# A change to a kernel

A Trainium2 kernel in raw Bass. Each change is traced through the code before it is run; then its result is given, and at the end why.

## The inputs

The reference program's inputs, by name, type and shape:

~~~text
L0_attn_a_x: float32 [2, 512, 256]
L0_attn_a_w_qkv: float32 [5120, 256]
L0_attn_a_w_o: float32 [256, 2048]
L0_attn_a_q_norm_w: float32 [128]
L0_attn_a_q_norm_b: float32 [128]
L0_attn_a_k_norm_w: float32 [128]
L0_attn_a_k_norm_b: float32 [128]
L0_attn_b_Wq: bfloat16 [256, 256]
L0_attn_b_bq: bfloat16 [256]
L0_attn_b_Wk: bfloat16 [256, 64]
L0_attn_b_bk: bfloat16 [64]
L0_attn_b_Wv: bfloat16 [256, 64]
L0_attn_b_bv: bfloat16 [64]
L0_attn_b_Wo: bfloat16 [256, 256]
L0_ffn_router_w: float32 [64, 256]
L0_ffn_router_bias: float32 [64]
L0_ffn_gate_w: float32 [64, 64, 256]
L0_ffn_up_w: float32 [64, 64, 256]
L0_ffn_down_w: float32 [64, 256, 64]
L0_ffn_sh_gate_w: float32 [2, 256, 256]
L0_ffn_sh_up_w: float32 [2, 256, 256]
L0_ffn_sh_down_w: float32 [2, 256, 256]
~~~

## The kernel

This version passes the check below. Parts that the changes do not touch are left out, as marked.

~~~python
from contextlib import ExitStack
import numpy as np
import concourse.bass as bass
from concourse import mybir
F32 = mybir.dt.float32
BF16 = mybir.dt.bfloat16
U32 = mybir.dt.uint32
ACT = mybir.ActivationFunctionType
ALU = mybir.AluOpType
AX = mybir.AxisListType.X
ds = bass.ds
P = 128
B, S, D = 2, 512, 256
N = B * S
NT = N // P
ST = S // P
KT = D // P
LN_EPS, HEAD_EPS = 1e-5, 1e-6
H, KV, HD = 16, 4, 128
REP = H // KV
# ... lines 21 to 23 left out
BH, BKV, BD = 16, 4, 16
BCOLS = (BH + 2 * BKV) * BD
SPLITS = 8
E, TOPK, F, CAP, SF = 64, 4, 64, 32, 512
SLOTS = E * CAP
EG = P // CAP
GROUPS = E // EG
LOW = 16300
ROUTE = 46
FT = SF // P
FAR = 4096.0
SCORE_AT = [2 * S - P, 2 * S, S, 0]
TURNED_AT = [0, S, 2 * S, 2 * S - P]
# ... lines 37 to 43 stand in the diff
        def sem(name):
            return ctx.enter_context(nc.semaphore(name))
        ps = ctx.enter_context(nc.psum_tensor("ps", [P, 8, 512], F32))
        wide = ps[:, 4:7, :].rearrange("p a b -> p (a b)")
        x = sb("x_res", [P, NT, D])
        xn = sb("xn", [P, NT, D])
        xnT = sb("xnT", [P, KT, N])
        ident = sb("ident", [P, P])
        identb = sb("identb", [P, P], BF16)
# ... lines 53 to 63 left out
        oT = sb("oT", [P, H, B, S], F32, in_a)
        wq = sb("w_qkv_a", [P, 2, KT, COLS], F32, in_a)
        wg = sb("w_gate", [P, KT, QC], F32, in_a)
# ... lines 67 to 113 left out
        xgT = turn[:, 0:2 * D].rearrange("p (a k s) -> p a k s", a=2, k=KT)
# ... lines 115 to 136 left out
        PAIR = 2 * (QW + KW)
        bt1, bt2, brot, br1 = [bflat[:, i * PAIR:(i + 1) * PAIR] for i in range(4)]
        bp1, bp2, bp3 = [bflat[:, 4 * PAIR + i * PAIR // 2:4 * PAIR + (i + 1) * PAIR // 2].bitcast(BF16) for i in range(3)]
        bqkv = bflat[:, 11 * PAIR // 2:11 * PAIR // 2 + ST * BCOLS].rearrange("p (n c) -> p n c", c=BCOLS)
        boT = xn[:].rearrange("p n d -> p (n d)").rearrange("p (k s) -> p k s", s=S)
        sb("low_area", [P, LOW])
        wd = sb("w_down", [P, E // 2, D])
        wsg = sb("w_sgate", [P, KT, SF])
        wsu = sb("w_sup", [P, KT, SF])
        wsd = sb("w_sdown", [P, FT, D])
        wr = sb("w_router", [P, KT, E])
        rbias = sb("rbias", [P, E])
        iota = sb("iota", [P, E])
        near = sb("near", [P, CAP])
        nought = sb("nought", [P, 2 * GROUPS], BF16)
        number = sb("number", [P, NT, 2], BF16)
        parity = sb("parity", [P, 2])
        tri = sb("tri", [P, P], BF16)
        ones = sb("ones", [P, P], BF16)
        wgu = sb("w_gateup", [P, KT, E, 2 * F])
        wb = sb("w_bqkv", [P, KT, BCOLS])
        wob = sb("w_bo", [P, BKV, D])
        bb = sb("b_bias", [P, BCOLS], BF16)
        bcos = sb("b_cos", [P, ST, 2, BD])
        bsin = sb("b_sin", [P, ST, 2, BD])
# ... lines 162 to 175 left out
        xnT_ready = sem("xnT_ready")
# ... lines 177 to 202 left out
        oT_done = sem("oT_done")
        wo_mm = sem("wo_mm")
        x_added = sem("x_added")
        stored = sem("stored")
        ld_sh = sem("ld_sh")
        ld_gu = sem("ld_gu")
        ld_dn = sem("ld_dn")
# ... lines 210 to 226 left out
        sd_mm = sem("sd_mm")
        sd_add = sem("sd_add")
# ... lines 229 to 241 left out
        ld_b = sem("ld_b")
        ld_bw = sem("ld_bw")
        bv_zero = sem("bv_zero")
        b_mm = sem("b_mm")
# ... lines 246 to 265 left out
        b_wo = sem("b_wo")
        TILES, HEADS = 2 * KV * ST, 2 * KV * REP
        LAST = HEADS + LAG + 1
# ... lines 269 to 300 left out
        def _(sp):
            sp.dma_start(x[:, 0:ST, :], t["x"][0].rearrange("(n p) d -> p n d", p=P)).then_inc(ld_x[0], 16)
            sp.dma_start(x[:, ST:NT, :], t["x"][1].rearrange("(n p) d -> p n d", p=P)).then_inc(ld_x[1], 16)
            sp.dma_start(ident[:], t["ident"]).then_inc(ld_const, 16)
            sp.dma_start(cosf[:], t["cosf"]).then_inc(ld_const, 16)
            sp.dma_start(sinf[:], t["sinf"]).then_inc(ld_const, 16)
            sp.dma_start(nvec[:], t["nvec"]).then_inc(ld_const, 16)
            sp.dma_start(identb[:], t["identb"]).then_inc(ld_const, 16)
            sp.dma_start(maskb[:], t["maskb"]).then_inc(ld_const, 16)
            for g in range(KV):
                if g >= 2:
                    sp.wait_ge(kv_mm, 8 * (g - 1))
                sp.dma_start(wq[:, g % 2], t["w_qkv"][g]).then_inc(ld_wq[g % 2], 16)
                if g >= 2:
                    sp.wait_ge(gate_mm, 8 * (g - 1))
                if g != 1:
                    sp.dma_start(wg[:], t["w_gate"][max(g - 1, 0)]).then_inc(ld_wg, 16)
                if g == 1:
# ... lines 319 to 337 stand in the diff
                    for g in range(GROUPS):
                        sp.wait_ge(xg_in[g], l * 16)
                sp.dma_start(xn_dram.rearrange("(n p) d -> p n d", p=P), xn[:]).then_inc(xn_out, 16)
# ... lines 341 to 353 stand in the diff
        def _(pool):
            pool.memset(half[:], -0.5).then_inc(half_ready, 1)
            pool.wait_ge(half_ready, 1)
            def ln_power(r, b):
                pool.wait_ge(ln_var, 2 * r + b + 1)
                at = slice(b * ST, (b + 1) * ST)
                pool.tensor_tensor(ln_rs[:, at], ln_ve[:, at], half[:, at], ALU.pow).then_inc(ln_rstd, 1)
            for b in range(B):
# ... lines 362 to 378 left out
            def small_heads():
                pool.memset(bv[:], 0.0).then_inc(bv_zero, 1)
                pool.wait_ge(ld_b, 3 * 16)
                for q in range(NT // 2):
                    pool.wait_ge(b_qkv, q + 1)
                    if q > 0:
                        pool.wait_ge(b_rot, q)
                    for n in range(2):
                        for c, (at, w) in enumerate(((0, QW), (QW, KW))):
                            heads = lambda v: v.rearrange("p (h d) -> p h d", d=BD)
                            tile = (q % 2) * 2 + n
                            pool.tensor_tensor(heads(bt1[:, 2 * at + n * w:2 * at + (n + 1) * w]), heads(bqkv[:, tile, at:at + w]),
                                               bcos[:, tile, c:c + 1].broadcast_to([P, w // BD, BD]), ALU.mult).then_inc(b_cosp, 1)
            def experts(l):
                def hidden(c):
                    pool.wait_ge(sh_act, l * 8 + c + 1)
                    pool.wait_ge(sh_up, l * 8 + c + 1)
                    at = hsh[:, c % FT, (c // FT) * S:(c // FT + 1) * S]
# ... lines 397 to 403 stand in the diff
                for c in range(8):
                    hidden(c)
                pool.wait_ge(tokens_ready, l + 1)
                pool.wait_ge(xn_out, (l + 1) * 16)
                pool.wait_ge(sh_h, (l + 1) * 8)
                for g in range(GROUPS):
                    pool.indirect_dma_start(
                        out=xg[:, g], out_offset=None, in_=xn_dram,
                        in_offset=bass.IndirectOffsetOnAxis(ap=token_of[:, g:g + 1], axis=0),
                        bounds_check=N - 1, oob_is_err=False).then_inc(xg_in[g], 16)
                for i in range(2):
                    pool.wait_ge(y_out[i], (l + 1) * GROUPS // 2 * 16)
                pool.wait_ge(slots_ready, l + 1)
                for n in range(NT):
                    if n >= 2 or l > 0:
                        pool.wait_ge(x_added, 2 * l * NT + NT + n - 1)
                    for j in range(TOPK):
                        pool.indirect_dma_start(
# ... lines 422 to 435 stand in the diff
                for c in range(NT // 2):
                    act.wait_ge(xn_turned, r * NT + 2 * c + 2)
                    nc.scalar.copy(xnT[:, :, c * 2 * P:(c + 1) * 2 * P].rearrange("p k (n q) -> p n k q", n=2),
                                   ps[:, TURN_AT[r] + c, :].rearrange("p (n k q) -> p n k q", n=2, k=KT)).then_inc(xnT_ready, 1)
            xnT_copies(0)
            for c in range(2):
                act.wait_ge(tab_turned, c + 1)
                nc.scalar.copy(biasT[:, c], ps[:, 4 + c, :]).then_inc(tab_ready, 1)
            def step(s, r, i=None):
# ... lines 445 to 453 left out
                if r >= LAG + 1:
                    act.wait_ge(gate_mm, s - LAG)
                    if r >= LAG + 3:
                        act.wait_ge(oT_done, s - LAG - 2)
                    nc.scalar.activation(gate[:, (r - LAG - 1) % 2], ps[:, 2, :], ACT.Tanh, scale=0.5).then_inc(gate_done, 1)
                if LAG <= r < LAST - 1:
# ... lines 460 to 462 left out
                    for bank, tiles in enumerate(IN_BANK):
                        act.wait_ge(max_done, (s - LAG) * NB + bank + 1)
                        for i4 in tiles:
                            at = SCORE_AT[i4]
                            op = nc.scalar.activation(probs[:, at:at + (i4 + 1) * P], wide[:, at:at + (i4 + 1) * P],
# ... lines 468 to 481 left out
            def small_heads():
                xnT_copies(2)
                act.wait_ge(bv_zero, 1)
                def step(s, r, i=None):
                    if r < BH:
                        if r >= 2:
                            act.wait_ge(b_pturned, s - 1)
                        kp = r % 2
                        banks = bank_set(r)
                        for bank, tiles in enumerate(IN_BANK):
                            act.wait_ge(b_max, s * NB + bank + 1)
                            for i4 in tiles:
                                at = SCORE_AT[i4]
                                op = nc.scalar.activation(bp[:, kp, at:at + (i4 + 1) * P], banks[:, at:at + (i4 + 1) * P],
                                                          ACT.Exp, bias=negmax[:, kp, i4:i4 + 1],
                                                          accum_out=sums[:, kp, i4:i4 + 1])
                            op.then_inc(b_exp, 1)
                    if 1 <= r <= BH:
                        act.wait_ge(b_pturned, s)
                        banks = bank_set(r - 1)
                        for a, z in ((0, S), (S, 2 * S), (2 * S, WIDE)):
                            nc.scalar.copy(bpT[:, (r - 1) % 4, a:z], banks[:, a:z]).then_inc(b_pT, 1)
                    if r >= 5 and (r - 2) % 4 == 3:
                        g = key_head(r - 5, i)
                        act.wait_ge(b_pv, g + (b * BKV + 1))
                        dst = boT[:, g] if i is None else boT[:, ds(g, 1)].rearrange("p a b -> p (a b)")
                        nc.scalar.copy(dst, ps[:, 3, :]).then_inc(b_oT, 1)
                for b in range(B):
                    for q in range(2 * b, 2 * b + 2):
                        act.wait_ge(b_qkv, q + 1)
                        n = (q % 2) * 2
                        nc.scalar.copy(bv[:, n:n + 2, :, 0:BD], bqkv[:, n:n + 2, QW + KW:]
                                       .rearrange("p n (h d) -> p n h d", d=BD)).then_inc(b_v, 1)
                    for n in range(ST):
                        act.wait_ge(b_turned, b * ST + n + 1)
                        banks = TURN_BANKS[n % 2]
                        for c in range(2):
                            nc.scalar.copy(bqT[:, 8 * c:8 * c + 8, n * P:(n + 1) * P],
                                           ps[:, banks[c], :].bitcast(BF16).rearrange("p (h q) -> p h q", q=P)).then_inc(b_qkT, 1)
                        nc.scalar.copy(bkT[:, :, n * P:(n + 1) * P],
                                       ps[:, banks[2], 0:2 * P].bitcast(BF16).rearrange("p (h q) -> p h q", q=P)).then_inc(b_qkT, 1)
                    small_steps(act, b, step)
            def experts(l):
                xnT_copies(2 * l + 1)
                act.wait_ge(shifted, l + 1)
                nc.scalar.activation(ex[:], lg[:], ACT.Exp).then_inc(ex_done, 1)
                for c in range(8):
                    act.wait_ge(sh_mm, (l * 8 + c + 1) * 2 - 1)
                    nc.scalar.activation(hsh[:, c % FT, (c // FT) * S:(c // FT + 1) * S], ps[:, c % 2, :],
                                         ACT.Silu).then_inc(sh_act, 1)
                    act.wait_ge(sh_mm, (l * 8 + c + 1) * 2)
                    if l > 0 and c == 0:
                        act.wait_ge(x_added, (2 * l + 1) * NT)
                    nc.scalar.copy(hup[:, c], ps[:, 2 + c % 2, :]).then_inc(sh_up, 1)
                for it in range(GROUPS + 2):
                    if it < GROUPS:
                        g, u = it, l * GROUPS + it
                        act.wait_ge(xg_turned, u + 1)
                        nc.scalar.copy(xgT[:, g % 2].rearrange("p k s -> p (k s)"),
                                       ps[:, g % 2, 0:KT * P]).then_inc(xgT_done, 1)
                    if 1 <= it <= GROUPS:
                        g, u = it - 1, l * GROUPS + it - 1
                        act.wait_ge(gu_mm, u + 1)
                        if g >= 2:
                            act.wait_ge(hg_done, 2 * u - 2)
                        nc.scalar.activation(gact[:, g % 2], ps[:, 2 + g % 2, 0:F], ACT.Silu).then_inc(gact_done, 1)
                    if it >= 2:
# ... lines 549 to 560 stand in the diff
                if r > 0:
                    dve.wait_ge(x_added, (r - 1) * NT + n + 1)
                dve.bn_stats(ln_st[:, n], x[:, n]).then_inc(ln_stats, 1)
            def ln_moments(r, b):
                for n in range(b * ST, (b + 1) * ST):
                    dve.wait_ge(ln_stats, r * NT + n + 1)
                    dve.bn_aggr(ln_mv[:, n], ln_st[:, n]).then_inc(ln_aggr, 1)
                dve.wait_ge(ln_aggr, r * NT + (b + 1) * ST)
                at = slice(b * ST, (b + 1) * ST)
                dve.tensor_scalar(ln_ve[:, at], ln_mv[:, at, 1], LN_EPS, None, ALU.add).then_inc(ln_var, 1)
            def ln_apply(r, b):
                dve.wait_ge(ln_rstd, 2 * r + b + 1)
                for n in range(b * ST, (b + 1) * ST):
                    dve.tensor_scalar(xn[:, n], x[:, n], ln_mv[:, n, 0:1], ln_rs[:, n:n + 1], ALU.subtract,
                                      ALU.mult).then_inc(xn_ready, 1)
            def ln_behind(r, n):
                ln_tile(r, n)
                if n % ST == ST - 1:
                    ln_moments(r, n // ST)
                if n == NT - 2 or n == NT - 1:
                    ln_apply(r, n - (NT - 2))
            for b in range(B):
                dve.wait_ge(ld_x[b], 16)
                for n in range(b * ST, (b + 1) * ST):
                    ln_tile(0, n)
                ln_moments(0, b)
            for b in range(B):
                ln_apply(0, b)
# ... lines 589 to 601 left out
                if c == 1:
                    dve.wait_ge(tab_turned, 1)
                ta, tb = [gate[:, n].rearrange("p (n d) -> p n d", d=HD) for n in range(2)]
                dve.tensor_tensor(halves(ta), halves(cosf[:]), over_tiles(b), ALU.mult).then_inc(tab_step, 1)
                dve.tensor_tensor(halves(tb), halves(sinf[:]), over_tiles(b, True), ALU.mult).then_inc(tab_step, 1)
                done += 4
                dve.wait_ge(tab_step, done)
                dve.tensor_tensor(ta, ta, tb, ALU.add).then_inc(tab_step, 1)
                done += 1
# ... lines 611 to 618 stand in the diff
                    n = (r - 1) % ST
                    dve.wait_ge(norm_done, s * J)
                    if r >= 2:
                        dve.wait_ge(qk_turned, s - 1)
                    swapped = lambda a: a.rearrange("p h (a b) -> p h a b", a=2)[:, :, ::-1, :]
                    plain = lambda a: a.rearrange("p h (a b) -> p h a b", a=2)
                    dve.tensor_tensor(plain(mb[:, 0:REP]), swapped(nq[:, 0:REP]),
                                      plain(rotB[:, 0, n:n + 1]).broadcast_to([P, REP, 2, HD // 2]), ALU.mult).then_inc(rotB_done, 1)
                    dve.tensor_tensor(plain(mb[:, REP:J]), swapped(nq[:, REP:J]), plain(rotB[:, 1, n:n + 1]),
# ... lines 628 to 665 left out
                if LAG <= r < LAST - 1:
                    kp = (r - LAG) % 2
                    for bank, tiles in enumerate(IN_BANK):
                        dve.wait_ge(s_mm, (s - LAG) * NB + bank + 1)
                        for i4 in tiles:
                            at = SCORE_AT[i4]
                            op = dve.tensor_reduce(negmax[:, kp, i4:i4 + 1], wide[:, at:at + (i4 + 1) * P], AX,
# ... lines 673 to 676 left out
                if LAG <= r < LAST - 1:
# ... lines 678 to 682 left out
                    for i4 in range(ST):
                        at = SCORE_AT[i4]
                        dve.tensor_scalar(probs[:, at:at + (i4 + 1) * P], probs[:, at:at + (i4 + 1) * P],
                                          rinv[:, i4:i4 + 1], 0.5, ALU.mult, ALU.mult).then_inc(p_normed, 1)
                if r >= LAG + 1:
# ... lines 688 to 693 left out
                    dve.scalar_tensor_tensor(out=dst, in0=gate[:, k % 2], scalar=1.0, in1=ps[:, 7, :], op0=ALU.add,
                                             op1=ALU.mult).then_inc(oT_done, 1)
# ... lines 696 to 706 left out
            def small_heads():
                dve.wait_ge(ld_b, 3 * 16)
                def step(s, r, i=None):
                    if r < BH:
                        banks = bank_set(r)
                        for bank, tiles in enumerate(IN_BANK):
                            dve.wait_ge(b_s, s * NB + bank + 1)
                            for i4 in tiles:
                                at = SCORE_AT[i4]
                                op = dve.tensor_reduce(negmax[:, r % 2, i4:i4 + 1], banks[:, at:at + (i4 + 1) * P], AX,
                                                       ALU.max, negate=True)
                            op.then_inc(b_max, 1)
                    if r < BH:
# ... lines 720 to 725 left out
                        for i4 in range(ST):
                            at = SCORE_AT[i4]
                            dve.tensor_scalar(bp[:, kp, at:at + (i4 + 1) * P], bp[:, kp, at:at + (i4 + 1) * P],
                                              rinv[:, i4:i4 + 1], None, ALU.mult).then_inc(b_norm, 1)
                    if r % 4 == 3:
                        g = key_head(r, i)
                        dve.wait_ge(b_v, 2 * b + 2)
                        if r > 3 or b > 0:
                            dve.wait_ge(b_pv, g + b * BKV)
                        src = bv[:, :, g] if i is None else bv[:, :, ds(g, 1)].rearrange("p a b c -> p a (b c)")
                        dve.tensor_copy(bvc[:], src).then_inc(b_vc, 1)
                for b in range(B):
                    for q in range(2 * b, 2 * b + 2):
                        dve.wait_ge(b_mm, 2 * q + 2)
# ... lines 740 to 746 stand in the diff
                        if q > 0:
                            dve.wait_ge(b_rot, q)
                        for n in range(2):
                            for c, (at, w) in enumerate(((0, QW), (QW, KW))):
                                heads = lambda v: v.rearrange("p (h u d) -> p h u d", u=2, d=BD // 2)
                                tile = (q % 2) * 2 + n
                                dve.tensor_tensor(heads(bt2[:, 2 * at + n * w:2 * at + (n + 1) * w]),
                                                  heads(bqkv[:, tile, at:at + w])[:, :, ::-1],
                                                  bsin[:, tile, c:c + 1].rearrange("p o (u d) -> p o u d", u=2)
# ... lines 756 to 776 left out
                                dve.wait_ge(b_parts, q + 1)
                            qv = v[:, 0:2 * QW].rearrange("p (h d) -> p h d", d=BD).unsqueeze(2)
                            kv = v[:, 2 * QW:].rearrange("p (h d) -> p h d", d=BD).unsqueeze(2)
                            dve.tensor_copy(bqs[:].rearrange("p n h c d -> p (n h) c d")[:, :, 3 * part:3 * part + w],
                                            qv.broadcast_to([P, 2 * BH, w, BD])).then_inc(b_stack, 1)
                            dve.tensor_copy(bks[:].rearrange("p n h c d -> p (n h) c d")[:, :, part::3],
                                            kv.broadcast_to([P, 2 * BKV, w, BD])).then_inc(b_stack, 1)
                    small_steps(dve, b, step)
                    for n in range(ST):
# ... lines 786 to 799 stand in the diff
                    nonlocal done
                    done += 1
                    op.then_inc(route, 1)
                def linked():
                    dve.wait_ge(route, done)
                over_e = lambda a: a.unsqueeze(2).broadcast_to([P, NT, E])
                bank = ps[:, 4, :].rearrange("p (n e) -> p n e", e=E)
                dve.wait_ge(r_mm, l + 1)
                link(dve.tensor_reduce(rmax[:], bank, AX, ALU.max))
                if l == 0:
                    dve.wait_ge(ld_sh, 12 * 16)
                link(dve.tensor_tensor(lb[:], bank, rbias[:].unsqueeze(1).broadcast_to([P, NT, E]), ALU.add))
# ... lines 812 to 821 left out
                link(dve.tensor_tensor(hot[:], iota[:].unsqueeze(1).unsqueeze(1).broadcast_to([P, TOPK, NT, E]),
# ... lines 823 to 839 left out
                for n in range(NT):
                    if n >= 3:
                        dve.wait_ge(mark_used, l * NT + n - 2)
                    dve.tensor_tensor(mark[n % 3], count[:, n].unsqueeze(2).broadcast_to([P, E, CAP]),
                                      near[:].unsqueeze(1).broadcast_to([P, E, CAP]), ALU.is_equal).then_inc(marked, 1)
# ... lines 845 to 850 left out
                for it in range(1, GROUPS + 3):
                    if it <= GROUPS:
# ... lines 853 to 856 left out
                        for c in range(2):
                            dve.scalar_tensor_tensor(out=hg[:, g % 2, c], in0=gact[:, g % 2], scalar=parity[:, c:c + 1],
# ... lines 859 to 890 left out
                for n in range(NT):
                    dve.wait_ge(sd_mm, l * NT + n + 1)
                    dve.tensor_tensor(x[:, n], x[:, n], ps[:, n % 2, 0:D], ALU.add).then_inc(sd_add, 1)
                    dve.wait_ge(rows_in[n % 2], (l * NT // 2 + n // 2 + 1) * TOPK * 16)
                    dve.wait_ge(sd_add, l * NT + n + 1)
                    for j in range(TOPK):
                        if j > 0:
                            dve.wait_ge(mixed, (l * NT + n) * (TOPK - 1) + j)
# ... lines 899 to 912 stand in the diff
                for n in range(b * ST, (b + 1) * ST):
                    pe.wait_ge(xn_ready, r * NT + n + 1)
                    for k in range(KT):
                        at = (n % 2 * KT + k) * P
                        mm = pe.transpose(ps[:, TURN_AT[r] + n // 2, at:at + P], xn[:, n, k * P:(k + 1) * P], ident[:])
                    mm.then_inc(xn_turned, 1)
            pe.wait_ge(ld_const, 6 * 16)
            for b in range(B):
                turn_xn(0, b)
# ... lines 922 to 926 left out
            pe.wait_ge(xnT_ready, NT // 2)
            pe.wait_ge(tab_ready, 2)
            def project(dst, s, r, i, a, b):
                st, n = (r // ST) % 2, r % ST
                col = st * S + n * P
                for k in range(KT):
# ... lines 933 to 936 left out
                    mm = pe.matmul(dst, xnT[:, k, col:col + P], w, start=(k == 0), stop=(k == KT - 1))
                return mm
            def project_out(n):
                if n == 0:
                    pe.wait_ge(ld_wo, 16)
                    pe.wait_ge(oT_done, HEADS - REP)
                if n == ST:
                    pe.wait_ge(oT_done, HEADS)
                if n >= len(OUT_BANK):
                    pe.wait_ge(x_added, n - len(OUT_BANK) + 1)
# ... lines 947 to 949 left out
                mm.then_inc(wo_mm, 1)
            def step(s, r, i=None):
# ... lines 952 to 954 left out
                if LAG <= r < LAST - 1:
# ... lines 956 to 961 left out
                    for bank, tiles in enumerate(IN_BANK):
                        if r >= LAG + 1:
                            pe.wait_ge(pT_done, (s - LAG - 1) * 3 + bank + 1)
                        for i4 in tiles:
                            at = SCORE_AT[i4]
                            pe.matmul(wide[:, at:at + (i4 + 1) * P], qT[:, st, h, i4 * P:(i4 + 1) * P],
                                      kT[:, st, 0:(i4 + 1) * P], start=True, stop=False)
                            mm = pe.matmul(wide[:, at + i4 * P:at + (i4 + 1) * P], identb[:], maskb[:], start=False,
                                           stop=True)
                        mm.then_inc(s_mm, 1)
                if r >= LAG + 1:
# ... lines 973 to 976 left out
                    if r >= LAG + 2:
                        pe.wait_ge(oT_done, s - LAG - 1)
# ... lines 979 to 1025 left out
                if LAG <= r < LAST - 1:
                    pe.wait_ge(p_normed, (s - LAG + 1) * ST)
                    for i4 in range(ST):
                        for j in range(i4 + 1):
                            src = SCORE_AT[i4] + j * P
                            at = TURNED_AT[j] + (i4 - j) * P
                            mm = pe.transpose(wide[:, at:at + P], probs[:, src:src + P], ident[:])
# ... lines 1033 to 1037 left out
                        pe.wait_ge(ld_wg, 16 * (g + 1))
                    if r <= TILES:
                        pe.wait_ge(qkT_done, 2 * s)
                    if r >= LAG + 1:
                        pe.wait_ge(gate_done, s - LAG)
                    for c in range(KT):
                        mm = pe.matmul(ps[:, 2, :], wg[:, c, h * HD:(h + 1) * HD], xnT[:, c, st * S:(st + 1) * S],
                                       start=(c == 0), stop=(c == KT - 1))
                    mm.then_inc(gate_mm, 1)
# ... lines 1047 to 1060 stand in the diff
                        for bank, tiles in enumerate(IN_BANK):
                            if r >= 2:
                                pe.wait_ge(b_pT, (s - 2) * 3 + bank + 1)
                            for i4 in tiles:
                                at = SCORE_AT[i4]
                                if i is None:
                                    q, k = bqT[:, r, i4 * P:(i4 + 1) * P], bkT[:, r // 4, 0:(i4 + 1) * P]
                                else:
                                    q = bqT[:, ds(i * 4 + r, 1), i4 * P:(i4 + 1) * P].rearrange("p a b -> p (a b)")
                                    k = bkT[:, ds(i + r // 4, 1), 0:(i4 + 1) * P].rearrange("p a b -> p (a b)")
                                pe.matmul(banks[:, at:at + (i4 + 1) * P], q, k, start=True, stop=False)
                                mm = pe.matmul(banks[:, at + i4 * P:at + (i4 + 1) * P], identb[:], maskb[:], start=False, stop=True)
                            mm.then_inc(b_s, 1)
                    if r >= 5 and (r - 2) % 4 == 3:
# ... lines 1075 to 1079 left out
                        for j in range(ST):
                            for h in range(4):
                                at, w = TURNED_AT[j], S - j * P
                                mm = pe.matmul(ps[h * 32:(h + 1) * 32, 3, j * P:S], bvc[:, j], bpT[:, h, at:at + w],
                                               start=(j == 0), stop=(j == ST - 1))
                        mm.then_inc(b_pv, 1)
                    if 1 <= r <= BH:
                        pe.wait_ge(b_norm, s * ST)
                        banks = bank_set(r - 1)
                        for i4 in range(ST):
                            for j in range(i4 + 1):
                                src = SCORE_AT[i4] + j * P
                                at = TURNED_AT[j] + (i4 - j) * P
                                mm = pe.transpose(banks[:, at:at + P], bp[:, (r - 1) % 2, src:src + P], ident[:])
                        mm.then_inc(b_pturned, 1)
# ... lines 1095 to 1106 stand in the diff
                        pe.wait_ge(b_stack, 6 * (m // 2 + 1))
                        if n >= 2:
                            pe.wait_ge(b_qkT, 3 * (m - 1))
                        for h in range(BH):
                            pe.transpose(ps[:, banks[h // 8], :].bitcast(BF16)[:, (h % 8) * P:(h % 8 + 1) * P],
                                         bqs[:, n % 2, h].rearrange("p a b -> p (a b)"), identb[:])
                        for h in range(BKV):
                            mm = pe.transpose(ps[:, banks[2], :].bitcast(BF16)[:, h * P:(h + 1) * P],
                                              bks[:, n % 2, h].rearrange("p a b -> p (a b)"), identb[:])
# ... lines 1116 to 1119 left out
                    for n in range(ST):
                        if n >= 2:
                            pe.wait_ge(x_added, 2 * NT + b * ST + n - 1)
# ... lines 1123 to 1125 left out
                        mm.then_inc(b_wo, 1)
            def experts(l):
                if l > 0:
                    for b in range(B):
                        turn_xn(3, b)
                pe.wait_ge(xnT_ready, (2 * l + 2) * NT // 2)
                if l == 0:
                    pe.wait_ge(ld_sh, 12 * 16)
                for n in range(NT):
                    for k in range(KT):
                        mm = pe.matmul(ps[:, 4, n * E:(n + 1) * E], xnT[:, k, n * P:(n + 1) * P], wr[:, k],
                                       start=(k == 0), stop=(k == KT - 1))
                mm.then_inc(r_mm, 1)
                tile = 0
                for c in range(8):
                    if c == 3:
                        pe.wait_ge(chosen_done, l + 1)
                        pe.matmul(ps[:, 5, :], tri[:], chosen[:].rearrange("p n e -> p (n e)"), start=True, stop=False)
                        for d in range(1, NT):
                            mm = pe.matmul(ps[:, 5, d * E:], ones[:], chosen[:, 0:NT - d].rearrange("p n e -> p (n e)"),
# ... lines 1146 to 1149 left out
                    for bank, w in ((c % 2, wsg), (2 + c % 2, wsu)):
                        for k in range(KT):
                            mm = pe.matmul(ps[:, bank, :], w[:, k, (c % FT) * P:(c % FT + 1) * P],
                                           xnT[:, k, (c // FT) * S:(c // FT + 1) * S], start=(k == 0), stop=(k == KT - 1))
                        mm.then_inc(sh_mm, 1)
                    while tile < MARKED_BY[c]:
                        pe.wait_ge(marked, l * NT + tile + 1)
                        if tile == 0:
                            pe.matmul(ps[:, 4, 0:2 * GROUPS], identb[:], nought[:], start=True, stop=False)
                        for g in range(GROUPS):
                            mm = pe.matmul(ps[:, 4, 2 * g:2 * g + 2], mark[tile % 3][:, g * EG:(g + 1) * EG, :].rearrange("p e c -> p (e c)"),
                                           number[:, tile], start=False, stop=(tile == NT - 1 and g == GROUPS - 1))
                        mm.then_inc(mark_used, 1)
                        tile += 1
                if l == 0:
                    pe.wait_ge(ld_gu, 16)
                    pe.wait_ge(ld_dn, 16)
                pe.wait_ge(sh_up, (l + 1) * 8)
                pe.wait_ge(tokens_ready, l + 1)
                for it in range(GROUPS + 3):
                    if it < GROUPS:
                        g = it
                        pe.wait_ge(xg_in[g], (l + 1) * 16)
                        for k in range(KT):
                            mm = pe.transpose(ps[:, g % 2, k * P:(k + 1) * P], xg[:, g, k * P:(k + 1) * P], ident[:])
                        mm.then_inc(xg_turned, 1)
                    if 1 <= it <= GROUPS:
# ... lines 1177 to 1180 left out
                        for k in range(KT):
                            for e in range(EG):
                                mm = pe.matmul(ps[e * CAP:(e + 1) * CAP, 2 + g % 2, 0:2 * F], xgT[:, g % 2, k, e * CAP:(e + 1) * CAP],
                                               wgu[:, k, g * EG + e], start=(k == 0), stop=(k == KT - 1))
# ... lines 1185 to 1191 left out
                    if it >= 3:
# ... lines 1193 to 1196 left out
                        for e in range(EG):
                            mm = pe.matmul(ps[e * CAP:(e + 1) * CAP, 6 + g % 2, 0:D], hgT[:, g % 2, e * CAP:(e + 1) * CAP],
                                           wd[:, (g * EG + e) // 2], start=True, stop=True)
                        mm.then_inc(dn_mm, 1)
                pe.wait_ge(sh_h, (l + 1) * 8)
                for n in range(NT):
                    if n >= 2:
                        pe.wait_ge(sd_add, l * NT + n - 1)
                    for f in range(FT):
# ... lines 1206 to 1217 stand in the diff
    ang = np.outer(np.arange(S, dtype=f), inv).astype(f)
    c, s = np.cos(ang).astype(f), np.sin(ang).astype(f)
    by_tile = lambda a: np.ascontiguousarray(a.reshape(ST, P, -1).transpose(1, 0, 2))
    bf = mybir.dt.np(BF16)
    mask = np.where(np.arange(P)[None, :] > np.arange(P)[:, None], f(-3e38), f(0))
    row = np.arange(P)
    inv = f(1) / (f(1e6) ** (np.arange(BD // 2, dtype=f) / f(BD // 2)))
    ang = np.outer(np.arange(S, dtype=f), inv).astype(f)
    bc, bs = np.cos(ang).astype(f), np.sin(ang).astype(f)
    for_both = lambda a: np.stack([by_tile(a * f(BD ** -0.5)), by_tile(a)], 2)
    return {
        "b_cos": for_both(np.concatenate([bc, bc], 1)),
        "b_sin": for_both(np.concatenate([-bs, bs], 1)),
        "iota": np.tile(np.arange(E, dtype=f), (P, 1)),
        "nought": np.zeros((P, 2 * GROUPS)).astype(bf),
        "near": np.tile(np.arange(CAP, dtype=f) - f(FAR), (P, 1)),
        "number": np.stack([np.tile(np.arange(NT), (P, 1)), np.tile(row[:, None], (1, NT))], 2).astype(f).astype(bf),
        "parity": np.stack([row // CAP % 2 == 0, row // CAP % 2 == 1], 1).astype(f),
        "tri": (row[:, None] < row[None, :]).astype(bf),
        "ones": np.ones((P, P)).astype(bf),
# ... lines 1238 to 1243 left out
def laid_out(i):
# ... lines 1245 to 1254 left out
    shared = lambda a: a.reshape(SF, KT, P).transpose(2, 1, 0)
# ... lines 1256 to 1258 left out
    return {
        "w_bqkv": np.concatenate(bw[0:3], 1).reshape(KT, P, BCOLS).transpose(1, 0, 2),
        "b_bias": rows(np.concatenate(bw[3:6])),
        "w_bo": wo_b.transpose(1, 0, 2),
        "w_sgate": shared(g("sh_gate_w")),
        "w_sup": shared(g("sh_up_w")),
        "w_sdown": g("sh_down_w").transpose(0, 2, 1).reshape(FT, P, D).transpose(1, 0, 2),
        "w_router": g("router_w").reshape(E, KT, P).transpose(2, 1, 0),
        "rbias": rows(g("router_bias")),
        "w_gateup": np.concatenate([g("gate_w"), g("up_w")], 1).reshape(E, 2 * F, KT, P).transpose(3, 2, 0, 1),
        "w_down": g("down_w").transpose(0, 2, 1).reshape(E // 2, P, D).transpose(1, 0, 2),
        "x": np.asarray(i["L0_attn_a_x"]),
        "w_qkv": w.reshape(KV, COLS, KT, P).transpose(0, 3, 2, 1),
        "w_gate": gate.reshape(KV, QC, KT, P).transpose(0, 3, 2, 1),
# ... lines 1273 to 1275 left out
def kernel(**inputs):
# ... lines 1277 to 1281 left out
    out = nc.dram_tensor("out_x", (B, S, D), F32, kind="ExternalOutput").ap()
    program(nc, t, out)
    got = run_bass_kernel_spmd(nc, [{f"in_{n}": a for n, a in arrays.items()}], core_ids=[0])
    return got.results[0]["out_x"]
~~~

## The check

Each version is built for the chip and then run in the instruction-level simulator with its race detector on. The run must end, and the outputs must be finite and agree with the reference within bounds. A version can fail by a data race, a semaphore race, a deadlock, NaN or inf, wrong values, a read of memory that it has not written, or a refusal by the build. The simulator fills memory that was never written with NaN and refuses most reads of bytes that still belong to an earlier tile. The race detector takes semaphore waits and drains, with what follows from them, as order. Queue order serves between TensorE's matmuls and transposes, except in the row-tile case below; on another engine it does not order a compute instruction's write after an earlier compute instruction's read, whatever the distance. It also counts as data races, when nothing orders them, two engines on one PSUM bank and 32-partition quadrant, reads included; two matmuls from different row tiles of one tiling mode into one bank and quadrant; and two Pool instructions in which different Q7 cores both read or both write the same 16 partitions, the cores being counted from each operand's start partition. A wait on an engine's compute instruction covers its earlier compute instructions. Most reads of SBUF or PSUM bytes last written under another tensor's name are refused, padding included.

## Change 1, to the kernel above

~~~diff
--- before.py
+++ after.py
@@ -37,7 +37,7 @@
 WIDE = 2 * S + 2 * P
 IN_BANK = [[3], [2, 0], [1]]
 NB = len(IN_BANK)
-def program(nc, t, out, upto=4):
+def program(nc, t, out):
     with ExitStack() as ctx:
         def sb(name, shape, dt=F32, stack=ctx):
             return stack.enter_context(nc.sbuf_tensor(name, shape, dt))
@@ -319,19 +319,15 @@
                     sp.dma_start(wo[:], t["w_o"]).then_inc(ld_wo, 16)
             sp.wait_ge(gate_mm, 8 * (KV - 1))
             sp.dma_start(wg[:], t["w_gate"][KV - 1]).then_inc(ld_wg, 16)
-            if upto >= 2:
-                sp.wait_ge(oT_done, HEADS)
-                for tile, name in ((wsg, "w_sgate"), (wsu, "w_sup"), (wsd, "w_sdown"), (wr, "w_router"),
-                                   (rbias, "rbias"), (iota, "iota"), (near, "near"), (number, "number"), (nought, "nought"), (parity, "parity"), (tri, "tri"), (ones, "ones")):
-                    sp.dma_start(tile[:], t[name]).then_inc(ld_sh, 16)
-                sp.dma_start(wgu[:], t["w_gateup"]).then_inc(ld_gu, 16)
-                sp.wait_ge(wo_mm, NT)
-                sp.dma_start(wd[:], t["w_down"]).then_inc(ld_dn, 16)
-            if upto >= 3:
-                for tile, name in ((bb, "b_bias"), (bcos, "b_cos"), (bsin, "b_sin")):
-                    sp.dma_start(tile[:], t[name]).then_inc(ld_b, 16)
-            def small_heads():
-                pass
+            sp.wait_ge(oT_done, HEADS)
+            for tile, name in ((wsg, "w_sgate"), (wsu, "w_sup"), (wsd, "w_sdown"), (wr, "w_router"),
+                               (rbias, "rbias"), (iota, "iota"), (near, "near"), (number, "number"), (nought, "nought"), (parity, "parity"), (tri, "tri"), (ones, "ones")):
+                sp.dma_start(tile[:], t[name]).then_inc(ld_sh, 16)
+            sp.dma_start(wgu[:], t["w_gateup"]).then_inc(ld_gu, 16)
+            sp.wait_ge(wo_mm, NT)
+            sp.dma_start(wd[:], t["w_down"]).then_inc(ld_dn, 16)
+            for tile, name in ((bb, "b_bias"), (bcos, "b_cos"), (bsin, "b_sin")):
+                sp.dma_start(tile[:], t[name]).then_inc(ld_b, 16)
             def experts(l):
                 sp.wait_ge(xn_ready, (2 * l + 2) * NT)
                 if l > 0:
@@ -341,13 +337,9 @@
                 for g in range(GROUPS):
                     sp.wait_ge(yg_done, l * GROUPS + g + 1)
                     sp.dma_start(y_dram[g * P:(g + 1) * P, :], yg[:, g % 2]).then_inc(y_out[g % 2], 16)
-            if upto >= 2:
-                experts(0)
-            if upto >= 3:
-                small_heads()
-            if upto >= 4:
-                experts(1)
-            sp.wait_ge(x_added, NT * upto)
+            experts(0)
+            experts(1)
+            sp.wait_ge(x_added, NT * 4)
             sp.dma_start(out.rearrange("b (n p) d -> p (b n) d", p=P), x[:]).then_inc(stored, 16)
             sp.wait_ge(stored, 16)
         @block.gpsimd
@@ -397,7 +389,7 @@
                     pool.tensor_tensor(at, at, hup[:, c], ALU.mult).then_inc(sh_h, 1)
                 for b in range(B):
                     ln_power(2 * l + 1, b)
-                if l == 0 and upto >= 3:
+                if l == 0:
                     pool.wait_ge(wo_mm, NT)
                     pool.dma_start(wb[:], t["w_bqkv"]).then_inc(ld_bw, 16)
                     pool.dma_start(wob[:], t["w_bo"]).then_inc(ld_bw, 16)
@@ -422,14 +414,11 @@
                             out=gath[:, n % 2, j], out_offset=None, in_=y_dram,
                             in_offset=bass.IndirectOffsetOnAxis(ap=slot_of[:, j, n:n + 1], axis=0),
                             bounds_check=SLOTS - 1, oob_is_err=False).then_inc(rows_in[n % 2], 16)
-                    if l == 0 and upto >= 3 and n >= NT - 2:
+                    if l == 0 and n >= NT - 2:
                         ln_power(2, n - (NT - 2))
-            if upto >= 2:
-                experts(0)
-            if upto >= 3:
-                small_heads()
-            if upto >= 4:
-                experts(1)
+            experts(0)
+            small_heads()
+            experts(1)
         @block.scalar
         def _(act):
             def xnT_copies(r):
@@ -549,12 +538,9 @@
                         g, u = it - 2, l * GROUPS + it - 2
                         act.wait_ge(hg_turned, u + 1)
                         nc.scalar.copy(hgT[:, g % 2], ps[:, 4, 0:P]).then_inc(hgT_done, 1)
-            if upto >= 2:
-                experts(0)
-            if upto >= 3:
-                small_heads()
-            if upto >= 4:
-                experts(1)
+            experts(0)
+            small_heads()
+            experts(1)
         @block.vector
         def _(dve):
             def ln_tile(r, n):
@@ -611,8 +597,7 @@
             def add_output(n):
                 dve.wait_ge(wo_mm, n + 1)
                 dve.tensor_tensor(x[:, n], x[:, n], ps[:, OUT_BANK[n % len(OUT_BANK)], 0:D], ALU.add).then_inc(x_added, 1)
-                if upto >= 2:
-                    ln_behind(1, n)
+                ln_behind(1, n)
             def step(s, r, i=None):
                 J = REP + 1
                 def rotated():
@@ -740,7 +725,7 @@
                         if q > 1:
                             dve.wait_ge(b_v, q - 1)
                         n = (q % 2) * 2
-                        dve.tensor_tensor(bqkv[:, n:n + 2], ps[:, 2 * n:2 * n + 2, 0:BCOLS],
+                        dve.tensor_tensor(bqkv[:, n:n + 2], ps[:, 2 + n:4 + n, 0:BCOLS],
                                           bb[:].unsqueeze(1).broadcast_to([P, 2, BCOLS]), ALU.add).then_inc(b_qkv, 1)
                     for q in range(2 * b, 2 * b + 2):
                         dve.wait_ge(b_qkv, q + 1)
@@ -786,14 +771,11 @@
                         dve.wait_ge(b_wo, b * ST + n + 1)
                         at = b * ST + n
                         dve.tensor_tensor(x[:, at], x[:, at], ps[:, n % 2, 0:D], ALU.add).then_inc(x_added, 1)
-                        if upto >= 4:
-                            ln_tile(3, at)
-                    if upto >= 4:
-                        ln_moments(3, b)
-                if upto >= 4:
-                    dve.wait_ge(b_wo, B * ST)
-                    for b in range(B):
-                        ln_apply(3, b)
+                        ln_tile(3, at)
+                    ln_moments(3, b)
+                dve.wait_ge(b_wo, B * ST)
+                for b in range(B):
+                    ln_apply(3, b)
             def experts(l):
                 done = l * ROUTE
                 def link(op):
@@ -899,14 +881,11 @@
                         dve.scalar_tensor_tensor(out=x[:, n], in0=gath[:, n % 2, j], scalar=share[:, j, n:n + 1],
                                                  in1=x[:, n], op0=ALU.mult, op1=ALU.add) \
                             .then_inc(mixed if j < TOPK - 1 else x_added, 1)
-                    if l == 0 and upto >= 3:
+                    if l == 0:
                         ln_behind(2, n)
-            if upto >= 2:
-                experts(0)
-            if upto >= 3:
-                small_heads()
-            if upto >= 4:
-                experts(1)
+            experts(0)
+            small_heads()
+            experts(1)
         @block.tensor
         def _(pe):
             def turn_xn(r, b):
@@ -1047,14 +1026,22 @@
             steps(pe, step)
             for n in range(ST, NT):
                 project_out(n)
-            if upto >= 2:
-                for b in range(B):
-                    turn_xn(1, b)
+            for b in range(B):
+                turn_xn(1, b)
             def small_heads():
-                for b in range(B):
-                    turn_xn(2, b)
+                def project_small(b):
+                    for n in range(ST):
+                        m = b * ST + n
+                        for k in range(KT):
+                            mm = pe.matmul(ps[:, 2 + n, 0:BCOLS], xnT[:, k, m * P:(m + 1) * P], wb[:, k],
+                                           start=(k == 0), stop=(k == KT - 1))
+                        mm.then_inc(b_mm, 1)
+                turn_xn(2, 0)
+                pe.wait_ge(xnT_ready, 2 * NT // 2 + ST // 2)
+                pe.wait_ge(ld_bw, 2 * 16)
+                project_small(0)
+                turn_xn(2, 1)
                 pe.wait_ge(xnT_ready, 3 * NT // 2)
-                pe.wait_ge(ld_bw, 2 * 16)
                 def step(s, r, i=None):
                     if r < BH:
                         banks = bank_set(r)
@@ -1095,12 +1082,7 @@
                 for b in range(B):
                     if b > 0:
                         pe.wait_ge(x_added, 2 * NT + ST * b)
-                    for n in range(ST):
-                        m = b * ST + n
-                        for k in range(KT):
-                            mm = pe.matmul(ps[:, n + n // 2 * 2, 0:BCOLS], xnT[:, k, m * P:(m + 1) * P], wb[:, k],
-                                           start=(k == 0), stop=(k == KT - 1))
-                        mm.then_inc(b_mm, 1)
+                        project_small(b)
                     for n in range(ST):
                         m = b * ST + n
                         banks = TURN_BANKS[n % 2]
@@ -1206,12 +1188,9 @@
                         mm = pe.matmul(ps[:, n % 2, 0:D], hsh[:, f, n * P:(n + 1) * P], wsd[:, f],
                                        start=(f == 0), stop=(f == FT - 1))
                     mm.then_inc(sd_mm, 1)
-            if upto >= 2:
-                experts(0)
-            if upto >= 3:
-                small_heads()
-            if upto >= 4:
-                experts(1)
+            experts(0)
+            small_heads()
+            experts(1)
 def constants():
     f = np.float32
     inv = f(1) / (f(1e6) ** (np.arange(0, HD, 2, dtype=f) / f(HD)))
~~~

### Trace

1. The hunks in order.
- `program` loses `upto=4`.
- SP: the loads of shared weights and of `bb`, `bcos`, `bsin` become unconditional. The empty `small_heads` goes, and the last wait becomes `NT * 4`.
- Pool: three `upto` guards go.
- ACT: its guards go.
- DVE: the guards around `ln_behind(1, n)`, `ln_tile(3, at)`, `ln_moments`, `ln_apply(3, b)` and `ln_behind(2, n)` go. The bias add now reads `ps[:, 2 + n:4 + n, 0:BCOLS]` instead of `2 * n:2 * n + 2`.
- PE: `project_small(b)` is new, writes bank `2 + n` and increments `b_mm`. It runs for b = 0 between `turn_xn(2, 0)` and `turn_xn(2, 1)`, with a new wait on `xnT_ready`; the old projection loop goes, and so do the guards.

2. Guards. The call is `program(nc, t, out)`, so `upto` was 4 and every guard was true. `NT * upto` = 32 = `NT * 4`. SP's `small_heads` was `pass`. No instruction or wait changes here, and the indented bodies keep their order.

3. Does the loop project batch 0 twice? The new `project_small(b)` stands at the indentation of `pe.wait_ge(x_added, 2 * NT + ST * b)`, inside `if b > 0:`. Batch 0 is projected once before the loop and batch 1 once inside it. `b_mm` reaches 4, then 8. DVE waits `2 * q + 2` = 2, 4 for b = 0 and 6, 8 for b = 1. The counts match.

4. Do the writer's and reader's banks agree? PE: n = 0, 1, 2, 3 writes banks 2, 3, 4, 5, with m = b*4 + n. DVE: q even gives n = 0, slice 2:4; q odd gives n = 2, slice 4:6. The first pair holds tiles 0 and 1 at `b_mm` 2, the second tiles 2 and 3 at `b_mm` 4. BCOLS = 24*16 = 384 fp32, which is 1536 bytes and fits one 2 KiB bank. Each bank holds one accumulation group with `start` at k = 0. The slice shape [P, 2, 384] is unchanged and VectorE may read PSUM.

5. Is `xnT` ready for batch 0? The new wait is `2 * NT // 2 + ST // 2` = 8 + 2 = 10. `xnT_copies(0)` and `(1)` give 4 and 8; in `(2)`, c = 0 and 1 give 9 and 10 and write columns 0 to 511. `project_small(0)` reads m = 0..3, also columns 0 to 511. ACT's c = 2, 3 write columns 512 to 1023, disjoint from those. Batch 1 comes after the wait for `3 * NT // 2` = 12. Only ACT increments this semaphore.

6. Can the earlier wait deadlock? ACT's c = 0 and 1 wait for `xn_turned` 18 and 20, both supplied by `turn_xn(2, 0)`. That needs `xn_ready` 17..20, from `ln_apply(2, 0)` behind n = 6 in DVE's experts. `turn_xn(2, 1)` needs 21..24 from `ln_apply(2, 1)`, behind n = 7. Neither needs a new PE result. `ld_bw` reaches 32 from Pool DMAs issued before the gathers. No cycle appears.

7. What may still be reading PSUM when batch 0 is projected? `xn_ready` 20 is posted after DVE's n = 6, so DVE can still be at n = 7, reading bank 1 through `ps[:, n % 2, 0:D]`. The Trainium skill's PSUM page states that engines meeting in one bank and quadrant collide even at different columns. The old banks 0 and 1 would have exposed this early projection to that; banks 2 to 5 avoid it. ACT's `gact` reads of banks 2 and 3 precede its `xnT_ready` 10 on its queue, so the wait covers them. DVE's experts reads of other banks precede its n = 6.

8. Does `turn_xn(2, 1)` overwrite the fresh projection? It writes `TURN_AT[2] + 2` and `+ 3`. The value of `TURN_AT` is left out. Four banks must fit in eight, so the base is at most 4. In the passing version `turn_xn(2, 0)` already ran on `xn_ready` 20 with DVE possibly in bank 1, so base 0 or 1 would have collided there. Base 4 gives batch 0 banks 4 and 5, already copied at `xnT_ready` 10, and batch 1 banks 6 and 7, free of the projection. Base 2 or 3 would put the second turn into bank 4 or 5 while DVE may read it. The printed lines do not select between these. Banks 2 to 5 are disjoint from the second turn only with base 4, which is consistent with the chosen layout but not proof. This stays the open risk.

9. With base 4, ACT reads banks 6 and 7 for c = 2, 3 while DVE reads 2 to 5: no shared bank. The next PE transposes wait `b_stack >= 6` for m = 0. DVE issues that stack copy after both bias adds of the batch, so the wait covers reads of all four banks, whatever `TURN_BANKS` holds. The wait for 12 covers ACT's copies.

10. Batch 1 now writes banks 2 and 3 instead of 0 and 1. `x_added >= 20` is met after all four output adds of batch 0, which follow DVE's attention reads. ACT's score copies feed `bpT`, and its bank 3 copy feeds `boT`, read by the output projection; the exact waits at lines 1116 to 1119 are left out. The finished `b_wo` values and `x_added` lie behind that data dependence. For b = 1, m = 4 waits `b_stack >= 18`, again after both q = 2 and q = 3 bias adds.

11. DVE may write `bqkv` before batch 1's `xn` has been turned. Does that touch `xn`? `boT` is the view on `xn`, while `bqkv` is in `bflat`, whose base is left out. `boT` and `bqkv` are used in the same phase, so a shared area is not indicated. ACT writes `boT` only after its own `xnT_copies(2)`, which waits for `xn_turned` 24. PE's experts matmuls precede `b_mm` on its queue, so their operands are finished with; the gathers were awaited through `rows_in`.

12. Weighing: counts, bank pairs, columns and waits agree. The riskiest new access is PE's write of banks 2 to 5 beside DVE's n = 7 and the second turn. The first is closed by `ps[:, 2 + n, 0:BCOLS]`, away from bank 1; the second rests on the unseen base of `TURN_AT[2]`. A race there would be the likeliest failure, but the printed lines establish none. The forecast is a pass.

Verdict before the run: it passes the check (chance of passing: 86 in 100).

### Result

The version passed the check.

## Why change 1 passed

A near version failed with a data race:

~~~text
PsumBankConflict: PSUM bank conflict (core 0): PE WRITE(ps) and the earlier DVE READ(ps) both use PSUM bank 1, partitions 0-31, and nothing orders them: the earlier instruction is DVE instruction #1127 and engine PE is only synchronized with DVE instructions through #1126.
Prior Instruction I-3480 : DVE TensorTensor wait:S[sd_mm]>=8 out=[dt.float32@x_res_set+1792:[[2048, 128], [1, 256]]] in=[dt.float32@x_res_set+1792:[[2048, 128], [1, 256]], dt.float32@ps_set+512:[[4096, 128], [1, 256]]] op=AluOpType.add  update:S[sd_add]++1
[cut]
~~~

From that version to this one:

~~~diff
--- before.py
+++ after.py
@@ -726,5 +726,5 @@
                             dve.wait_ge(b_v, q - 1)
                         n = (q % 2) * 2
-                        dve.tensor_tensor(bqkv[:, n:n + 2], ps[:, 2 * n:2 * n + 2, 0:BCOLS],
+                        dve.tensor_tensor(bqkv[:, n:n + 2], ps[:, 2 + n:4 + n, 0:BCOLS],
                                           bb[:].unsqueeze(1).broadcast_to([P, 2, BCOLS]), ALU.add).then_inc(b_qkv, 1)
                     for q in range(2 * b, 2 * b + 2):
@@ -1034,5 +1034,5 @@
                         m = b * ST + n
                         for k in range(KT):
-                            mm = pe.matmul(ps[:, n + n // 2 * 2, 0:BCOLS], xnT[:, k, m * P:(m + 1) * P], wb[:, k],
+                            mm = pe.matmul(ps[:, 2 + n, 0:BCOLS], xnT[:, k, m * P:(m + 1) * P], wb[:, k],
                                            start=(k == 0), stop=(k == KT - 1))
                         mm.then_inc(b_mm, 1)
@@ -1042,4 +1042,5 @@
                 project_small(0)
                 turn_xn(2, 1)
+                pe.wait_ge(xnT_ready, 3 * NT // 2)
                 def step(s, r, i=None):
                     if r < BH:
@@ -1081,5 +1082,4 @@
                 for b in range(B):
                     if b > 0:
-                        pe.wait_ge(xnT_ready, 3 * NT // 2)
                         pe.wait_ge(x_added, 2 * NT + ST * b)
                         project_small(b)
~~~

The change projects batch 0 before `turn_xn(2, 1)`. By then PE has waited only for `xnT_ready` 10, which rests on `xn_ready` 20. DVE posts that from `ln_apply(2, 0)` behind n = 6, so the n = 7 add, which reads `ps[:, n % 2, 0:D]` in bank 1, may still be running. `ps[:, 2 + n, 0:BCOLS]` puts the four tiles in banks 2 to 5, and the DVE read `ps[:, 2 + n:4 + n, 0:BCOLS]` follows them.

The near version kept `n + n // 2 * 2`, that is banks 0, 1, 4, 5. Its message names a PE write of bank 1 against DVE #1127, which waits `sd_mm` >= 8 and reads `ps_set+512`: the n = 7 add. PE was synchronised through #1126, likely the last `ln_apply(2, 0)` instruction. The PE side is not printed; it is likely `project_small(0)` at n = 1.

The kernel before the change used bank 1 safely. Its projection stood after the wait for `xnT_ready` 12, which needs `xn_ready` 24, posted behind the n = 7 add.

The rule, one bank and quadrant for two engines only in order, comes from the message and the Trainium skill's PSUM page.

On a chip. No chip run of this version is shown, and a pass in the simulator leaves that open.

The trace in hindsight. The forecast was right, and step 7 decided it: it found the n = 7 read and the banks that avoid it. One phrase there is false: "The old banks 0 and 1 would have exposed this early projection". Only bank 1 was exposed. The last read of bank 0 is at n = 6, ahead of `xn_ready` 20, so the wait covers it. Step 1 also miscounts: the diff removes five `upto` guards on Pool, two inside `experts` and three around the calls, not three. Nothing in the forecast rests on that count.

Steps 8 and 9 rested on the left-out `TURN_AT`. The passing run settles the doubt about the second turn in the simulator: bases 2 and 3 would put it in bank 4 or 5 beside an unordered DVE read, so base 4 is likely. Step 10 leaned on unseen waits and step 11 on the unseen base of `bflat`; the run raised nothing on either.

To carry over. When a matmul is moved ahead of a wait, find for each other engine the last instruction that the matmul's remaining waits cover, and check that no later PSUM access there, read or write, that is not itself ordered after the matmul shares a bank and quadrant with it.
